# A change to a kernel

A Trainium2 kernel in raw Bass. Each change is traced through the code before it is run; then its result is given, and at the end why.

## The inputs

From the reference program:

~~~python
kernel_name = 'mk_vit_tower_d1_tok_img768_r4_1944f4'
~~~

The reference program's inputs, by name, type and shape:

~~~text
x: float32 [32, 3, 96, 96]
L0_tok_ln1_g: float32 [768]
L0_tok_ln1_b: float32 [768]
L0_tok_Wl: float32 [768, 192]
L0_tok_bl: float32 [192]
L0_tok_ln2_g: float32 [192]
L0_tok_ln2_b: float32 [192]
L0_attn_W_qkv: float32 [192, 576]
L0_attn_b_qkv: float32 [576]
L0_attn_W_out: float32 [192, 192]
L0_attn_b_out: float32 [192]
L0_ffn_w_router: float32 [192, 8]
L0_ffn_wi: float32 [8, 192, 768]
L0_ffn_wo: float32 [8, 768, 192]
~~~

## The kernel

This version passes the check below. Parts that the changes do not touch are left out, as marked.

~~~python
from contextlib import ExitStack
import concourse.bass as bass
from concourse import mybir
ALU = mybir.AluOpType
ACT = mybir.ActivationFunctionType
AX = mybir.AxisListType
F32 = mybir.dt.float32
F32R = mybir.dt.float32r
BF16 = mybir.dt.bfloat16
P = 128
B, C_IN, IMG = 32, 3, 96
PATCH = 16
SIDE = IMG // PATCH
T = SIDE * SIDE
N = B * T
NT = N // P
D_PATCH = PATCH * PATCH * C_IN
KJ = D_PATCH // P
D = 192
DH = D // 2
DT = D - P
HEADS, HD = 12, 16
H6 = DH // HD
HG = HEADS // H6
H3 = 3
G3 = HEADS // H3
PAIRS = B // 2
QROWS = 64 + T
NE = 8
GROUPS = 8
S = N // GROUPS
CAP = max(int(2 * 1.25 * S / NE), 4)
SLOTS = GROUPS * CAP
FF = 768
FM = FF // P
GP = GROUPS // 2
PS = 2 * CAP
PTOK = 2 * S
SHIFT = P - (2 * P - S)
ROWS = B // 2 * SIDE
QI = 8
NQ = B // QI
CHUNK = QI * T
QP = QI // 2
EPS = 1e-5
NEG = -1e30
LG = 256
LATE = NQ // 4 * 3 * QP - 1
assert all((LATE + i - 4 + 1) * 2 * T >= (i + 1) * P for i in range(NT))
assert SHIFT == S - P and NT == GROUPS + 1 and ROWS == DH
TABLES = 16 + NT
R_LSH, R_PICK2, R_SLOTBF = 2, 11, 21
def build(nc, x, ln1_g, ln1_b, Wl, bl, ln2_g, ln2_b, W_qkv, b_qkv, W_out, b_out, w_router, wi, wo, out, taps=None):
    v_dram = nc.dram_tensor("v_scratch", (N, D), F32, kind="Internal").ap()
    with ExitStack() as ctx:
        def sb(name, shape, dt=F32, where=ctx):
            return where.enter_context(nc.sbuf_tensor(name, shape, dt))
        def sem(name):
            return ctx.enter_context(nc.semaphore(name))
        bank = [ctx.enter_context(nc.psum_tensor(f"bank{i}", [P, 512], F32)) for i in range(8)]
# ... lines 61 to 65 left out
        minus_half = sb("minus_half", [P, NT])
# ... lines 67 to 71 left out
        moments = sb("moments", [P, NT, 2])
        rstd = sb("rstd", [P, NT])
        wr_sb = sb("wr_sb", [DH, 2, NE])
        wout_sb = sb("wout_sb", [DH, 2, D])
        bout_bc = sb("bout_bc", [P, D])
# ... lines 77 to 79 left out
        before = sb("before", [P, NT, P], BF16)
# ... lines 81 to 103 left out
            k_tmp = sb("k_tmp", [DH, 3, CHUNK], where=r2)
# ... lines 105 to 108 left out
            k_diag = sb("k_diag", [DH, 2, HG, H6, CHUNK], where=r2)
# ... lines 110 to 113 left out
            head_rows = sb("head_rows", [DH, H6], where=r2)
# ... lines 115 to 123 left out
                pmom = sb("pmom", [ROWS, 2, SIDE, 2], where=r4)
# ... lines 125 to 164 left out
        wl_in, aff_in, bias_in, wq_in, wo_in, bqk_in = sem("wl_in"), sem("aff_in"), sem("bias_in"), sem("wq_in"), sem("wo_in"), sem("bqk_in")
        wi_in = [sem(f"wi_in{i}") for i in range(2)]
        consts, vones, tables, scratch = sem("consts"), sem("vones"), sem("tables"), sem("scratch")
        bank_set = sem("bank_set")
        pstat_done, pmom_done, prstd_done, pshift_done, pnorm_act, pnorm_dve = (sem(s) for s in ("pstat_done", "pmom_done", "prstd_done", "pshift_done", "pnorm_act", "pnorm_dve"))
        pt_made, pt_act, pt_dve = sem("pt_made"), sem("pt_act"), sem("pt_dve")
        emb_made, emb_out = sem("emb_made"), sem("emb_out")
        st_done, mo_done, var_done, rstd_done = sem("st_done"), sem("mo_done"), sem("var_done"), sem("rstd_done")
        centred, norm_done, gain_done = sem("centred"), sem("norm_done"), sem("gain_done")
        aT_made, aT_done = sem("aT_made"), sem("aT_done")
        v_made, v_out, v_stored, v_loaded, v_ready = sem("v_made"), sem("v_out"), [sem(f"v_stored{i}") for i in range(3)], [sem(f"v_loaded{i}") for i in range(2)], sem("v_ready")
        masks = sem("masks")
        qk_made, q_out, k_out, k_ready = sem("qk_made"), sem("q_out"), sem("k_out"), sem("k_ready")
        sc_made, sm_masked, sm_max, sm_shift, p_done = sem("sc_made"), sem("sm_masked"), sem("sm_max"), sem("sm_shift"), sem("p_done")
        pT_made, pT_done, o_made, rs_done, o_done, oT_made, oT_done = (sem(s) for s in ("pT_made", "pT_done", "o_made", "rs_done", "o_done", "oT_made", "oT_done"))
        wout_made, res1 = sem("wout_made"), sem("res1")
        lg_made, route, ex_done, prio_made, slotT_made, slotT_done, ahi_done, alo_done = (sem(s) for s in ("lg_made", "route", "ex_done", "prio_made", "slotT_made", "slotT_done", "ahi_done", "alo_done"))
        d01_done, disp_made, ein_act, ein_dve, gate_made, gate_done = (sem(s) for s in ("d01_done", "disp_made", "ein_act", "ein_dve", "gate_made", "gate_done"))
        whi_done, wlo_done = sem("whi_done"), sem("wlo_done")
# ... lines 184 to 186 left out
        def y_bank(e, q, k):
            return bank[(6, 0, 2, 6)[q] + k if e == NE - 1 else 6 + k]
        LAST_BANKS = (4, 5, 0, 1)
        BATCHES = [range(0, 4), range(4, NT)]
        LN_SETS = [("emb", t, BATCHES[t]) for t in range(2)]
        ctx.enter_context(nc.allow_non_contiguous_dma("row-sized runs"))
        block = ctx.enter_context(nc.Block())
        def patch_unit(u):
            t, w, j = u // (2 * KJ), u // KJ % 2, u % KJ
            src = bank[u % 4][:, 0:3 * ROWS].rearrange("p (w r) -> p w r", w=3)
            dst = pT[:, j, t * ROWS * SIDE:(t + 1) * ROWS * SIDE].rearrange("p (r w) -> p w r", w=SIDE)[:, 3 * w:3 * w + 3, :]
            gain, bias = (v[:, j % 2, j // 2:j // 2 + 1] for v in (g1_sb, b1_sb))
            return src, dst, gain, bias
        @block.sync
        def _(sp):
            xv = x.rearrange("(t b) c (h q) w -> t c b h (q w)", t=2, q=PATCH)
            for t in range(2):
                for c in range(C_IN):
                    sp.dma_start(xin[:, t, c * PATCH:(c + 1) * PATCH, :, :], xv[t, c]).then_inc(x_in[t][c], 16)
                if t == 0:
                    sp.dma_start(wl_sb[:], Wl.rearrange("(f n c) e -> n f c e", f=2, c=C_IN)).then_inc(wl_in, 16)
            for dst, src in ((bl_bc, bl), (g2_bc, ln2_g), (b2_bc, ln2_b), (bv_bc, b_qkv[2 * D:3 * D])):
                sp.dma_start(dst[:], src.rearrange("(o n) -> o n", o=1).to_broadcast([P, D])).then_inc(bias_in, 16)
            for i in range(2):
                sp.dma_start(bqk_sb[:, i, :], b_qkv[i * D:(i + 1) * D].rearrange("(g p) -> p g", g=HG)).then_inc(bqk_in, 16)
            sp.dma_start(wqkv_sb[:], W_qkv.rearrange("(k p) n -> p k n", k=2)).then_inc(wq_in, 16)
            sp.dma_start(wout_sb[:], W_out.rearrange("(k p) n -> p k n", k=2)).then_inc(wo_in, 16)
            sp.dma_start(wr_sb[:], w_router.rearrange("(k p) n -> p k n", k=2)).then_inc(wo_in, 16)
            sp.dma_start(bout_bc[:], b_out.rearrange("(o n) -> o n", o=1).to_broadcast([P, D])).then_inc(wo_in, 16)
            def store_values(tiles):
                for i in tiles:
                    sp.wait_ge(v_out, i + 1)
                    sp.dma_start(v_dram[i * P:(i + 1) * P, :], v_sb[:, i % 3, :]).then_inc(v_stored[i % 3], 16)
            def load_values(q):
                for i in range(-(-q * CHUNK // P), -(-(q + 1) * CHUNK // P)):
                    sp.wait_ge(v_stored[i % 3], 16 * (i // 3 + 1))
                if q >= 1:
                    sp.wait_ge(v_ready, q)
                vq = v_dram[q * CHUNK:(q + 1) * CHUNK, :].rearrange("(b k) d -> k b d", k=T)
                for r in range(H3):
                    sp.dma_start(v_rep[r * T:(r + 1) * T, :, :], vq).then_inc(v_loaded[q % 2], 16)
            store_values(range(3))
            load_values(0)
            store_values(range(3, NT))
            for q in range(1, NQ):
                load_values(q)
            sp.wait_ge(tables, TABLES)
            for e in range(NE):
                if e >= 2:
                    sp.wait_ge(wlo_done, 2 * (e - 1))
                sp.dma_start(wi_raw[:, e % 2, 0, :], wi[e, 0:P, :]).then_inc(wi_in[e % 2], 16)
                for r in range(2):
                    sp.dma_start(wi_raw[r * DT:(r + 1) * DT, e % 2, 1, :], wi[e, P:D, :]).then_inc(wi_in[e % 2], 16)
                sp.dma_start(wo_raw[:, e % 2, :, :], wo[e].rearrange("(m p) d -> p m d", m=FM)).then_inc(wi_in[e % 2], 16)
            for i in range(NT):
                sp.wait_ge(fin_done, i + 1)
                sp.dma_start(out[i * P:(i + 1) * P, :], a[:, i, :]).then_inc(out_sent, 16)
            sp.wait_ge(out_sent, 16 * NT)
            if taps:
                for nm, ap in taps.items():
                    src = locals_[nm]
                    sp.dma_start(ap, src[:]).then_inc(out_sent, 16)
                sp.wait_ge(out_sent, 16 * (NT + len(taps)))
        locals_ = dict(h=h, a=a, aT=aT, qT=qT, oT=oT, gate=gate, slot=slot, slotT=slotT, y_acc=y_acc, pT=pT, k_diag=k_diag, v_diag=v_diag, ein_hi=ein_hi, probs=probs, sm=sm)
        @block.gpsimd
        def _(gp):
# ... lines 253 to 312 left out
            gp.iota(slot_no[:], pattern=[[64, 2], [1, CAP]], base=1, channel_multiplier=0, allow_small_or_imprecise_dtypes=True).then_inc(tables, 1)
            gp.iota(slot_of_row[:], pattern=[[0, 1]], base=1, channel_multiplier=1, allow_small_or_imprecise_dtypes=True).then_inc(tables, 1)
            gp.memset(second_row[:], 64.0 - CAP).then_inc(tables, 1)
            gp.wait_ge(tables, 9)
            gp.tensor_tensor(ones[:], row_ge[:], col_ge[:], ALU.subtract).then_inc(tables, 1)
            gp.affine_select(out=prev_tile[:], in_=prev_tile[:], compare_op=ALU.is_gt, fill=0.0, base=0,
                             pattern=[[SHIFT, NT], [-1, P]], channel_multiplier=0).then_inc(tables, 1)
            gp.affine_select(out=next_tile[:], in_=next_tile[:], compare_op=ALU.is_ge, fill=0.0, base=0,
                             pattern=[[-SHIFT, NT], [1, P]], channel_multiplier=0).then_inc(tables, 1)
            gp.tensor_copy(parity[:], row_ge[:, :, 0]).then_inc(tables, 1)
            gp.affine_select(out=second_row[:], in_=second_row[:], compare_op=ALU.is_ge, fill=0.0, base=-CAP,
                             pattern=[[0, 1]], channel_multiplier=1).then_inc(tables, 1)
            patch_rstd(1)
            gp.wait_ge(tables, 14)
            gp.tensor_tensor(col_ge[:], ones[:], ones[:], ALU.mult).then_inc(scratch, 1)
            gp.wait_ge(scratch, 2)
            gp.tensor_scalar(same[:], col_ge[:], -1.0, 1.0, ALU.mult, ALU.add).then_inc(scratch, 1)
            gp.wait_ge(scratch, 3)
            gp.affine_select(out=before[:], in_=same[:], compare_op=ALU.is_gt, fill=0.0, base=0,
                             pattern=[[0, NT], [1, P]], channel_multiplier=-1).then_inc(tables, 1)
            gp.tensor_tensor(slot_of_row[:], slot_of_row[:], second_row[:], ALU.add).then_inc(tables, 1)
            for t in range(NT):
                scale, off = (64.0, 0.0) if t % 2 else (-64.0, 64.0)
                gp.tensor_scalar(parity[:, t:t + 1], parity[:, t:t + 1], scale, off, ALU.mult, ALU.add).then_inc(tables, 1)
            for n in range(4):
                tiles = BATCHES[n // 2]
                lo, hi = tiles[0], tiles[-1] + 1
                gp.wait_ge(mo_done, [4, 8, 13, 18][n])
                gp.tensor_scalar(rstd[:, lo:hi], moments[:, lo:hi, 1], EPS, None, ALU.add).then_inc(var_done, 1)
                gp.wait_ge(var_done, n + 1)
                gp.tensor_tensor(rstd[:, lo:hi], rstd[:, lo:hi], minus_half[:, lo:hi], ALU.pow).then_inc(rstd_done, 1)
                if n == 1:
                    for b in range(2 * QI):
                        gp.tensor_copy(v_diag[:, b, :, :, HD], own_head[:, None, :].to_broadcast([H3 * T, G3, H3])).then_inc(vones, 1)
            for q in range(NQ):
                if q >= 2:
                    gp.wait_ge(sc_made, QP * (q - 1))
                for g in range(HG):
                    n = q * HG + g
                    gp.wait_ge(k_out, n + 1)
                    gp.tensor_tensor(k_diag[:, q % 2, g, :, :], k_tmp[:, n % 3, None, :].to_broadcast([DH, H6, CHUNK]),
                                     head_rows[:, :, None].to_broadcast([DH, H6, CHUNK]), ALU.mult).then_inc(k_ready, 1)
                if q >= 2:
                    gp.wait_ge(o_made, QP * (q - 1))
                gp.wait_ge(v_loaded[q % 2], 16 * H3 * (q // 2 + 1))
                for b in range(QI):
                    ins = gp.tensor_tensor(v_diag[:, q % 2 * QI + b, :, :, 0:HD],
                                           v_rep[:, b, :].rearrange("p (g h d) -> p g h d", g=G3, h=H3),
                                           own_head[:, None, :, None].to_broadcast([H3 * T, G3, H3, HD]), ALU.mult)
                ins.then_inc(v_ready, 1)
            def split_up(e):
                s = e % 2
                gp.wait_ge(whi_done, 2 * e + 1)
                gp.tensor_tensor(wi_lo[:, s, :, :], wi_raw[:, s, :, :], wi_hi[:, s, :, :].bitcast(F32), ALU.subtract).then_inc(wlo_done, 1)
            def split_down(e):
                s = e % 2
                gp.wait_ge(whi_done, 2 * e + 2)
                gp.tensor_tensor(wo_lo[:, s, :, :], wo_raw[:, s, :, 0:P], wo_hi[:, s, :, 0:P].bitcast(F32), ALU.subtract)
                gp.tensor_tensor(wo_hi[:, s, :, D:2 * P], wo_raw[:, s, :, P:D], wo_hi[:, s, :, P:D].bitcast(F32), ALU.subtract).then_inc(wlo_done, 1)
            for i in range(NT):
                gp.wait_ge(mo_done, 2 * NT + i + 1)
                gp.tensor_scalar(rstd[:, i:i + 1], moments[:, i, 1:2], EPS, None, ALU.add).then_inc(var_done, 1)
                gp.wait_ge(var_done, 4 + i + 1)
                gp.tensor_tensor(rstd[:, i:i + 1], rstd[:, i:i + 1], minus_half[:, i:i + 1], ALU.pow).then_inc(rstd_done, 1)
                if i == 1:
                    split_up(0)
                if i == 2:
                    split_down(0)
                if i == 4:
                    split_up(1)
# ... lines 383 to 392 left out
        def _(act):
            act.dma_start(g1_sb[:], ln1_g.rearrange("(f n c) -> n f c", f=2, c=C_IN)).then_inc(aff_in, 16)
            act.dma_start(b1_sb[:], ln1_b.rearrange("(f n c) -> n f c", f=2, c=C_IN)).then_inc(aff_in, 16)
            def patch_norm_act(t):
                act.wait_ge(pshift_done, 2 * t + 2)
                if t:
                    act.wait_ge(pt_made, 2 * KJ * t)
                for w in range(SIDE // 2, SIDE):
                    act.activation(xn[:, w, :].rearrange("p (r e) -> p r e", e=PATCH), xin[:, t, :, w, :], ACT.Identity,
                                   bias=pshift[:, t, w:w + 1], scale=prstd[:, t, w:w + 1]).then_inc(pnorm_act, 1)
            def patches_out(t, w):
                for u in range(KJ * (2 * t + w), KJ * (2 * t + w + 1), 2):
                    src, dst, gain, bias = patch_unit(u)
                    act.wait_ge(pt_made, u + 1)
                    act.activation(dst, src, ACT.Identity, bias=bias, scale=gain).then_inc(pt_act, 1)
            act.wait_ge(consts, 8)
            act.activation(act_warm[:], minus_half[:, 0:1], ACT.Identity)
            act.wait_ge(aff_in, 32)
            patch_norm_act(0)
            patches_out(0, 0)
            patches_out(0, 1)
            patch_norm_act(1)
            patches_out(1, 0)
            patches_out(1, 1)
            def transposed_out(i):
                act.wait_ge(aT_made, i + 1)
                act.activation(aT[:, :, i * P:(i + 1) * P], bank[6 + i % 2][0:DH, 0:2 * P].rearrange("p (k n) -> p k n", k=2),
                               ACT.Copy).then_inc(aT_done, 1)
            for i in BATCHES[0]:
                transposed_out(i)
            act.wait_ge(bqk_in, 32)
            def key_out(n):
                act.wait_ge(qk_made, 2 * n + 2)
                if n >= 3:
                    act.wait_ge(k_ready, n - 2)
                act.activation(k_tmp[:, n % 3, :], bank[7][0:DH, 0:CHUNK], ACT.Identity,
                               bias=bqk_sb[:, 1, n % HG:n % HG + 1]).then_inc(k_out, 1)
            def round_up_weights(e):
                s = e % 2
                act.wait_ge(wi_in[s], 16 * 4 * (e // 2 + 1))
                if e >= 2:
                    act.wait_ge(up_made, FM * (e - 1))
                act.activation(wi_hi[:, s, :, :], wi_raw[:, s, :, :], ACT.Copy).then_inc(whi_done, 1)
            def round_down_weights(e):
                s = e % 2
                if e >= 2:
                    act.wait_ge(down_made, e - 1)
                act.activation(wo_hi[:, s, :, 0:D], wo_raw[:, s, :, :], ACT.Copy).then_inc(whi_done, 1)
            def late_transposed(i):
                act.wait_ge(aT_made, NT + i + 1)
                act.activation(aT[:, :, i * P:(i + 1) * P], bank[7][0:DH, 0:2 * P].rearrange("p (k n) -> p k n", k=2), ACT.Copy).then_inc(aT_done, 1)
            for n in range(HG):
                key_out(n)
            for i in BATCHES[1]:
                transposed_out(i)
            for step in range(PAIRS + 4):
                p = step - 1
                if 0 <= p < PAIRS:
                    act.wait_ge(sm_shift, p + 1)
                    if p >= 2:
                        act.wait_ge(pT_made, p - 1)
                    act.activation(probs[:, p % 2, :, :], sm[:, p % 2, :, :], ACT.Exp, scale=HD ** -0.5).then_inc(p_done, 1)
                p = step - 2
                if 0 <= p < PAIRS:
# ... lines 457 to 459 left out
                    act.activation(probsT[:, p % 2, :, :], bank[2 + p % 2][0:H3 * T, 0:G3 * QROWS].rearrange("p (g q) -> p g q", g=G3),
                                   ACT.Copy).then_inc(pT_done, 1)
                p = step - 4
                if 0 <= p < PAIRS:
# ... lines 464 to 490 left out
            def eo_high(e):
                for r in range(2):
                    act.wait_ge(eo_made, 2 * e + r + 1)
                    if e >= 1:
                        act.wait_ge(y_made, 2 * GP * e)
                    if e == 0 and r == 0:
                        act.wait_ge(gate_done, 1)
                    for q in (2 * r, 2 * r + 1):
                        act.activation(eo_split[:, q, 0:D], bank[4 + r][0:PS, q % 2 * D:(q % 2 + 1) * D], ACT.Copy,
                                       scale=gate_slot[:, GP * e + q:GP * e + q + 1]).then_inc(eohi_done, 1)
            for e in range(NE):
# ... lines 502 to 515 left out
                for k in range(2):
                    act.activation(eoT[:, k, :], bank[2 + k][:, 0:SLOTS], ACT.Copy).then_inc(eoT_done, 1)
            eo_high(NE - 1)
        @block.tensor
        def _(pe):
            pe.wait_ge(consts, 12)
            pe.wait_ge(bank_set, 3)
            def embed(i):
                for j in range(KJ):
                    mm = pe.matmul(bank[(4 + i) % 8][:, 0:D], pT[:, j, i * P:(i + 1) * P], wl_sb[:, j % 2, j // 2, :],
                                   start=(j == 0), stop=(j == KJ - 1))
                mm.then_inc(emb_made, 1)
            for t in range(2):
                for v in range(2 * KJ):
                    u = 2 * KJ * t + v
                    j, w = v % KJ, v // KJ
                    if j == 0:
                        pe.wait_ge((pnorm_dve, pnorm_act)[w], SIDE // 2 * (t + 1))
                    if u >= 4:
                        pe.wait_ge(pt_act if u % 2 == 0 else pt_dve, (u - 4) // 2 + 1)
                    for k in range(3):
                        src = xn[:, 3 * w + k, j * P:(j + 1) * P]
                        mm = pe.transpose(bank[u % 4][:, k * ROWS:(k + 1) * ROWS], src, identity[0:ROWS, 0:ROWS])
                    mm.then_inc(pt_made, 1)
                pe.wait_ge(pt_act, KJ * (t + 1))
                pe.wait_ge(pt_dve, KJ * (t + 1))
                pe.wait_ge(wl_in, 16)
                for i in BATCHES[t]:
                    if i >= 8:
                        pe.wait_ge(emb_out, i - 7)
                    embed(i)
            def transpose_norm(i):
                pe.wait_ge(norm_done, [*range(4 + 1, 8 + 1), *range(13 + 1, 18 + 1)][i])
                if i >= 2:
                    pe.wait_ge(aT_done, i - 1)
                if i == 4:
                    pe.wait_ge(q_out, HG)
                    pe.wait_ge(k_out, HG)
                for k in range(2):
                    mm = pe.transpose(bank[6 + i % 2][0:DH, k * P:(k + 1) * P], a[:, i, k * DH:(k + 1) * DH], identity[:])
                mm.then_inc(aT_made, 1)
            def values(i):
                pe.wait_ge(aT_done, i + 1)
                if i == 0:
                    pe.wait_ge(wq_in, 16)
                if i >= 2:
                    pe.wait_ge(v_out, i - 1)
                for k in range(2):
                    mm = pe.matmul(bank[4 + i % 2][:, 0:D], aT[:, k, i * P:(i + 1) * P], wqkv_sb[:, k, 2 * D:3 * D], start=(k == 0), stop=(k == 1))
                mm.then_inc(v_made, 1)
            def project(n):
                q, g = n // HG, n % HG
                for i in range(2):
                    if n == 0:
                        pe.wait_ge(aT_done, len(BATCHES[0]))
                    else:
                        pe.wait_ge(k_out if i else q_out, n)
                    if n == HG:
                        pe.wait_ge(aT_done, NT)
# ... lines 575 to 583 left out
            def late_project(i):
                if i == 0:
                    pe.wait_ge(wo_in, 48)
                    pe.wait_ge(q_out, HG * NQ)
                    pe.wait_ge(k_out, HG * NQ)
                pe.wait_ge(oT_done, min(PAIRS, -(-(i + 1) * P // (2 * T))))
                if i:
                    pe.wait_ge(res1, i)
                for k in range(2):
                    mm = pe.matmul(bank[6][:, 0:D], oT[0:DH, k, i * P:(i + 1) * P], wout_sb[:, k, :], start=(k == 0), stop=(k == 1))
                mm.then_inc(wout_made, 1)
            def late_transpose(i):
                pe.wait_ge(norm_done, 2 * NT + i + 1)
                if i:
                    pe.wait_ge(aT_done, NT + i)
                for k in range(2):
                    mm = pe.transpose(bank[7][0:DH, k * P:(k + 1) * P], a[:, i, k * DH:(k + 1) * DH], identity[:])
                mm.then_inc(aT_made, 1)
            def logits(i):
                pe.wait_ge(aT_done, NT + i + 1)
                for k in range(2):
                    mm = pe.matmul(bank[7][:, LG + i * NE:LG + (i + 1) * NE], aT[:, k, i * P:(i + 1) * P], wr_sb[:, k, :], start=(k == 0), stop=(k == 1))
                mm.then_inc(lg_made, 1)
# ... lines 607 to 612 left out
            for step in range(PAIRS + 4):
                p = step
                if p < PAIRS:
                    if p % QP == 0:
                        pe.wait_ge(q_out, HG * (p // QP + 1))
                        pe.wait_ge(k_ready, HG * (p // QP + 1))
                    if p >= 2:
                        pe.wait_ge(sm_masked, p - 1)
                    for b in range(2):
                        tok = (2 * p + b) % QI * T
                        s = p // QP % 2
                        for g in range(HG):
                            mm = pe.matmul(bank[p % 2][64 * b:64 * b + T, g * H6 * T:(g + 1) * H6 * T], qT[:, s, g, tok:tok + T],
                                           k_diag[:, s, g, :, tok:tok + T], start=True, stop=True)
                    mm.then_inc(sc_made, 1)
                if step % QP < HG and step // QP + 1 < NQ:
                    project((step // QP + 1) * HG + step % QP)
# ... lines 630 to 639 left out
                if 0 <= p < PAIRS:
                    pe.wait_ge(pT_done, p + 1)
                    if p % QP == 0:
                        pe.wait_ge(v_ready, p // QP + 1)
                    if p == 0:
                        pe.wait_ge(v_out, NT)
                        pe.wait_ge(vones, 2 * QI)
                    if p >= 1:
                        pe.wait_ge(o_done, p)
# ... lines 649 to 708 left out
            def gates_to_slots(q):
                for e in range(NE):
                    n = 2 * (GP * e + q)
                    mm = pe.matmul(bank[6][0:PS, n:n + 2], gate_rows[:, e, q * PS:(q + 1) * PS], sum_halves[:, e, :], start=True, stop=True)
                mm.then_inc(gate_made, 1)
            def transpose_out(e):
                pe.wait_ge(eoT_done, 2 * e + 2)
                for r in range(2):
                    pe.wait_ge(comb_done, GP * (e + 1))
                    for gg in range(2):
                        rows = slice((2 * r + gg) * PS, (2 * r + gg + 1) * PS)
                        pe.transpose(bank[4 + r][0:PS, gg * D:gg * D + P], eoT[:, 0, rows], identity[:])
                        mm = pe.matmul(bank[4 + r][0:PS, gg * D + P:(gg + 1) * D], eoT[:, 1, rows], fold[:], start=True, stop=True)
                    mm.then_inc(eo_made, 1)
            def slots_bc(e, q):
                n = GP * e + q
                if e == 0 and q == 0:
                    pe.wait_ge(slotT_done, 2)
                if q >= 2:
                    pe.wait_ge(comb_done, n - 1)
                elif e >= 1:
                    pe.wait_ge(eolo_done, GP * e)
                    pe.wait_ge(eohi_done, GP * e)
                pe.matmul(bank[4 + q % 2][0:PS, 0:PTOK], pick[:, e, :], slotT[:, q * PTOK:(q + 1) * PTOK], start=True, stop=True).then_inc(bc_made, 1)
# ... lines 733 to 781 left out
                    def tail_columns():
                        return pe.matmul(bank[3][:, 0:SLOTS], wo_hi[:, s, m, P:2 * P], hid_hi[:, m, :], start=(m == 0), stop=(m == FM - 1))
# ... lines 784 to 796 left out
            def back_to_tokens(i):
                pe.wait_ge(y_done, 2 * GP * (NE - 1) + 2 * -(-(i + 1) * P // PTOK))
                if i >= 4:
                    pe.wait_ge(fin_done, i - 3)
                elif i < 2:
                    pe.wait_ge(eolo_done, GP * NE)
                b = LAST_BANKS[i % 4]
                pe.transpose(bank[b][:, 0:P], y_acc[:, 0, i * P:(i + 1) * P], identity[:])
                mm = pe.matmul(bank[b][:, P:D], y_acc[:, 1, i * P:(i + 1) * P], fold[:], start=True, stop=True)
                mm.then_inc(yt_made, 1)
# ... lines 807 to 814 left out
        def _(dve):
            def normalize(i, src, dst, n):
                dve.tensor_scalar(dst, src, moments[:, i, 0:1], rstd[:, i:i + 1], ALU.subtract, ALU.mult).then_inc(norm_done, 1)
            def statistics(tiles, n0):
                for n, i in enumerate(tiles):
                    dve.bn_stats(stats[:, i, :], h[:, i, :]).then_inc(st_done, 1)
                for n, i in enumerate(tiles):
                    dve.wait_ge(st_done, n0 + n + 1)
                    dve.bn_aggr(moments[:, i, :], stats[:, i, :]).then_inc(mo_done, 1)
            def channel_stats(t, c, ws):
                for w in ws:
                    if w == ws[0]:
                        dve.wait_ge(x_in[t][c], 16)
                    dve.bn_stats(pstats[:, t, w, c, :], xin[:, t, c * PATCH:(c + 1) * PATCH, w, :]).then_inc(pstat_done, 1)
            def patch_moments(t, ws):
                for w in ws:
                    dve.wait_ge(pstat_done, SIDE * (C_IN * t + 2) + w + 1)
                    dve.bn_aggr(pmom[:, t, w, :], pstats[:, t, w, :, :]).then_inc(pmom_done, 1)
            def patch_norm(t):
                dve.wait_ge(prstd_done, 4 * t + 2)
                if t:
                    dve.wait_ge(pt_made, KJ * (2 * t - 1))
                dve.wait_ge(pmom_done, SIDE * t + SIDE // 2)
                for w in range(SIDE // 2):
                    dve.tensor_scalar(xn[:, w, :].rearrange("p (r e) -> p r e", e=PATCH), xin[:, t, :, w, :], pmom[:, t, w, 0:1], prstd[:, t, w:w + 1], ALU.subtract, ALU.mult).then_inc(pnorm_dve, 1)
            def add_bias(i):
                dve.wait_ge(emb_made, i + 1)
                dve.tensor_tensor(h[:, i, :], bank[(4 + i) % 8][:, 0:D], bl_bc[:], ALU.add).then_inc(emb_out, 1)
            def embedded(t, between):
# ... lines 844 to 858 left out
                for n in range(w):
                    between(2, n)
                dve.wait_ge(rstd_done, 2 * t + 2)
                for n, i in enumerate(tiles):
                    normalize(i, h[:, i, :], a[:, i, :], 0)
                    between(3, n)
            def value_out(i):
                dve.wait_ge(v_made, i + 1)
                if i >= 3:
                    dve.wait_ge(v_stored[i % 3], 16 * (i // 3))
                dve.tensor_tensor(v_sb[:, i % 3, :], bank[4 + i % 2][:, 0:D], bv_bc[:], ALU.add).then_inc(v_out, 1)
            def query_out(n):
                q, g = n // HG, n % HG
                if n == 0:
                    dve.wait_ge(bqk_in, 32)
                dve.wait_ge(qk_made, 2 * n + 1)
                if q >= 2:
                    dve.wait_ge(sc_made, QP * (q - 1))
                dve.tensor_scalar(qT[:, q % 2, g, :], bank[6][0:DH, 0:CHUNK], bqk_sb[:, 0, g:g + 1], None, ALU.add).then_inc(q_out, 1)
            def patch_out(u):
                src, dst, gain, bias = patch_unit(u)
                dve.wait_ge(pt_made, u + 1)
                dve.tensor_scalar(dst, src, gain, bias, ALU.mult, ALU.add).then_inc(pt_dve, 1)
            for i in (0, 1, 4):
                dve.memset(bank[i][:], 1.0).then_inc(bank_set, 1)
            left, right = range(0, SIDE // 2), range(SIDE // 2, SIDE)
            for c in range(C_IN):
                for ws in (left, right):
                    channel_stats(0, c, ws)
                    if c == C_IN - 1:
                        patch_moments(0, ws)
            patch_norm(0)
            dve.wait_ge(aff_in, 32)
            for n, u in enumerate(range(1, 2 * KJ, 2)):
                patch_out(u)
                channel_stats(1, n // 2, (left, right)[n % 2])
                if n // 2 == C_IN - 1:
                    patch_moments(1, (left, right)[n % 2])
            patch_norm(1)
            for u in range(2 * KJ + 1, 4 * KJ, 2):
                patch_out(u)
            dve.wait_ge(bias_in, 64)
            for i in BATCHES[0]:
                add_bias(i)
            embedded(0, lambda stage, n: add_bias(4 + n) if stage == 2 else None)
            add_bias(NT - 1)
            def first_values_and_queries(stage, n):
                todo = {(0, 2): (value_out, 0), (0, 4): (value_out, 1), (1, 2): (value_out, 2), (1, 4): (value_out, 3),
                        (2, 0): (query_out, 0), (3, 1): (query_out, 1)}
                if (stage, n) in todo:
                    f, k = todo[stage, n]
                    f(k)
            embedded(1, first_values_and_queries)
            for i in BATCHES[1]:
                value_out(i)
            def late_residual(i):
                dve.wait_ge(wout_made, i + 1)
                dve.wait_ge(gain_done, i + 1)
                dve.tensor_tensor(h[:, i, :], bank[6][:, 0:D], h[:, i, :], ALU.add).then_inc(res1, 1)
                dve.wait_ge(res1, i + 1)
                statistics([i], 2 * NT + i)
            def late_normalize(i):
                dve.wait_ge(rstd_done, 4 + i + 1)
                normalize(i, h[:, i, :], a[:, i, :], 0)
            dve.wait_ge(masks, 8)
            for step in range(PAIRS + 4):
                p = step
                if p < PAIRS:
                    s = p % 2
                    dve.wait_ge(sc_made, p + 1)
                    if p >= 2:
                        dve.wait_ge(p_done, p - 1)
                    dve.tensor_tensor(sm[:, s, :, :], bank[s][0:QROWS, 0:HEADS * T].rearrange("p (h k) -> p h k", h=HEADS),
                                      causal[:, None, :].to_broadcast([QROWS, HEADS, T]), ALU.add).then_inc(sm_masked, 1)
                    dve.wait_ge(sm_masked, p + 1)
                    dve.tensor_reduce(smax[:, s, :], sm[:, s, :, :], AX.X, ALU.max).then_inc(sm_max, 1)
                    dve.wait_ge(sm_max, p + 1)
                    dve.tensor_tensor(sm[:, s, :, :], sm[:, s, :, :], smax[:, s, :, None].to_broadcast([QROWS, HEADS, T]), ALU.subtract).then_inc(sm_shift, 1)
                if step % QP < HG and step // QP + 1 < NQ:
                    query_out((step // QP + 1) * HG + step % QP)
                p = step - 3
                if 0 <= p < PAIRS:
# ... lines 941 to 944 left out
                    dve.wait_ge(rs_done, p + 1)
                    if p >= 2:
                        dve.wait_ge(oT_made, p - 1)
                    dve.tensor_tensor(o_sb[:, s, :, :], o[:, :, 0:HD], rsum[:, s, :, None].to_broadcast([QROWS, HEADS, HD]), ALU.mult).then_inc(o_done, 1)
                if step >= LATE + 1:
                    late_normalize(step - LATE - 1)
                if step == LATE - 1:
                    dve.wait_ge(wo_in, 48)
                if 0 <= step - LATE + 1 < NT:
                    i = step - LATE + 1
                    dve.tensor_tensor(h[:, i, :], h[:, i, :], bout_bc[:], ALU.add).then_inc(gain_done, 1)
                if step >= LATE:
                    late_residual(step - LATE)
            late_normalize(NT - 1)
            count = [0]
            def link(ins):
                count[0] += 1
                ins.then_inc(route, 1)
                dve.wait_ge(route, count[0])
            def bc(ap):
                return ap[:, :, None].to_broadcast([P, NT, NE])
            exp_bc = expert_no[:, None, :].to_broadcast([P, NT, NE])
            dve.wait_ge(lg_made, NT)
            dve.wait_ge(tables, TABLES)
            logit = bank[7][:, LG:LG + NT * NE].rearrange("p (t e) -> p t e", t=NT)
            link(dve.tensor_reduce(top[:, 0, :], logit, AX.X, ALU.max))
# ... lines 971 to 995 left out
            def ein_last(g):
                dve.wait_ge(disp_made, 4 * g + 3)
                dve.tensor_copy(ein_tail[:, :, g * CAP:(g + 1) * CAP],
                                bank[4 * (g % 2) + 2][:, 0:NE * CAP].rearrange("p (e c) -> p e c", e=NE)).then_inc(ein_dve, 1)
# ... lines 1000 to 1013 left out
            def eo_low(e):
                for r in range(2):
                    dve.wait_ge(eohi_done, GP * e + 2 * r + 2)
                    for q in (2 * r, 2 * r + 1):
                        for src, dst in (((P, D), (D, 2 * P)), ((0, P), (2 * P, 3 * P))):
                            ins = dve.scalar_tensor_tensor(eo_split[:, q, dst[0]:dst[1]], bank[4 + r][0:PS, q % 2 * D + src[0]:q % 2 * D + src[1]],
                                                           gate_slot[:, GP * e + q:GP * e + q + 1], eo_split[:, q, src[0]:src[1]].bitcast(F32),
                                                           ALU.mult, ALU.subtract)
                        ins.then_inc(eolo_done, 1)
            def add_y(e, q):
                for k in range(2):
                    n = 2 * (GP * e + q) + k
                    dve.wait_ge(y_made, n + 1)
                    dst = y_acc[:, k, q * PTOK:(q + 1) * PTOK]
                    if e == 0:
                        dve.tensor_copy(dst, bank[6 + k][:, 0:PTOK]).then_inc(y_done, 1)
                    else:
                        dve.wait_ge(y_done, n + 1 - 2 * GP)
                        dve.tensor_tensor(dst, y_bank(e, q, k)[:, 0:PTOK], dst, ALU.add).then_inc(y_done, 1)
            def slot_rows(e, q):
                n = GP * e + q
                dve.wait_ge(bc_made, n + 1)
                if e >= 2:
                    dve.wait_ge(y_made, 2 * GP * (e - 2) + 2 * q + 2)
                dve.tensor_scalar(comb[:, e % 2, q, :], bank[4 + q % 2][0:PS, 0:PTOK], slot_of_row[:], None, ALU.is_equal).then_inc(comb_done, 1)
# ... lines 1039 to 1054 left out
            def finish(i):
                dve.wait_ge(yt_made, i + 1)
                dve.tensor_tensor(a[:, i, :], bank[LAST_BANKS[i % 4]][:, 0:D], h[:, i, :], ALU.add).then_inc(fin_done, 1)
# ... lines 1058 to 1067 left out
_NAMES = ["x", "L0_tok_ln1_g", "L0_tok_ln1_b", "L0_tok_Wl", "L0_tok_bl", "L0_tok_ln2_g", "L0_tok_ln2_b",
          "L0_attn_W_qkv", "L0_attn_b_qkv", "L0_attn_W_out", "L0_attn_b_out", "L0_ffn_w_router", "L0_ffn_wi", "L0_ffn_wo"]
def kernel(**inputs):
# ... lines 1071 to 1075 left out
    for name in _NAMES:
        arrays[name] = np.ascontiguousarray(inputs[name])
        args.append(nc.dram_tensor(name, arrays[name].shape, F32, kind="ExternalInput").ap())
    out = nc.dram_tensor("out", (N, D), F32, kind="ExternalOutput").ap()
# ... lines 1080 to 1083 left out
~~~

## The check

Each version is built for the chip and then run in the instruction-level simulator with its race detector on. The run must end, and the outputs must be finite and agree with the reference within bounds. A version can fail by a data race, a semaphore race, a deadlock, NaN or inf, wrong values, a read of memory that it has not written, or a refusal by the build. The simulator fills memory that was never written with NaN and refuses most reads of bytes that still belong to an earlier tile. The race detector takes semaphore waits and drains, with what follows from them, as order. Queue order serves between TensorE's matmuls and transposes, except in the row-tile case below; on another engine it does not order a compute instruction's write after an earlier compute instruction's read, whatever the distance. It also counts as data races, when nothing orders them, two engines on one PSUM bank and 32-partition quadrant, reads included; two matmuls from different row tiles of one tiling mode into one bank and quadrant; and two Pool instructions in which different Q7 cores both read or both write the same 16 partitions, the cores being counted from each operand's start partition. A wait on an engine's compute instruction covers its earlier compute instructions. Most reads of SBUF or PSUM bytes last written under another tensor's name are refused, padding included.

## Change 1, to the kernel above

~~~diff
--- before.py
+++ after.py
@@ -22,6 +22,7 @@
 HEADS, HD = 12, 16
 H6 = DH // HD
 HG = HEADS // H6
+KP = 4
 H3 = 3
 G3 = HEADS // H3
 PAIRS = B // 2
@@ -44,6 +45,7 @@
 QP = QI // 2
 EPS = 1e-5
 NEG = -1e30
+STATS_BETWEEN = 1
 LG = 256
 LATE = NQ // 4 * 3 * QP - 1
 assert all((LATE + i - 4 + 1) * 2 * T >= (i + 1) * P for i in range(NT))
@@ -174,7 +176,7 @@
         aT_made, aT_done = sem("aT_made"), sem("aT_done")
         v_made, v_out, v_stored, v_loaded, v_ready = sem("v_made"), sem("v_out"), [sem(f"v_stored{i}") for i in range(3)], [sem(f"v_loaded{i}") for i in range(2)], sem("v_ready")
         masks = sem("masks")
-        qk_made, q_out, k_out, k_ready = sem("qk_made"), sem("q_out"), sem("k_out"), sem("k_ready")
+        qk_made, k_ready_act, q_out, k_out, k_ready = sem("qk_made"), sem("k_ready_act"), sem("q_out"), sem("k_out"), sem("k_ready")
         sc_made, sm_masked, sm_max, sm_shift, p_done = sem("sc_made"), sem("sm_masked"), sem("sm_max"), sem("sm_shift"), sem("p_done")
         pT_made, pT_done, o_made, rs_done, o_done, oT_made, oT_done = (sem(s) for s in ("pT_made", "pT_done", "o_made", "rs_done", "o_done", "oT_made", "oT_done"))
         wout_made, res1 = sem("wout_made"), sem("res1")
@@ -197,6 +199,14 @@
             dst = pT[:, j, t * ROWS * SIDE:(t + 1) * ROWS * SIDE].rearrange("p (r w) -> p w r", w=SIDE)[:, 3 * w:3 * w + 3, :]
             gain, bias = (v[:, j % 2, j // 2:j // 2 + 1] for v in (g1_sb, b1_sb))
             return src, dst, gain, bias
+        UNITS = range(4 * KJ)
+        dve_units = [u for u in UNITS if u % 2 or u == 0]
+        act_units = [u for u in UNITS if u not in dve_units]
+        def wait_unit_out(pe, u):
+            if u in dve_units:
+                pe.wait_ge(pt_dve, dve_units.index(u) + 1)
+            else:
+                pe.wait_ge(pt_act, act_units.index(u) + 1)
         @block.sync
         def _(sp):
             xv = x.rearrange("(t b) c (h q) w -> t c b h (q w)", t=2, q=PATCH)
@@ -344,22 +354,36 @@
                 if n == 1:
                     for b in range(2 * QI):
                         gp.tensor_copy(v_diag[:, b, :, :, HD], own_head[:, None, :].to_broadcast([H3 * T, G3, H3])).then_inc(vones, 1)
+            def late_rstd(i):
+                gp.wait_ge(mo_done, 2 * NT + i + 1)
+                gp.tensor_scalar(rstd[:, i:i + 1], moments[:, i, 1:2], EPS, None, ALU.add).then_inc(var_done, 1)
+                gp.wait_ge(var_done, 4 + i + 1)
+                gp.tensor_tensor(rstd[:, i:i + 1], rstd[:, i:i + 1], minus_half[:, i:i + 1], ALU.pow).then_inc(rstd_done, 1)
+            def add_output_bias(n):
+                lo, hi = BATCHES[n][0], BATCHES[n][-1] + 1
+                gp.wait_ge(wo_in, 48)
+                gp.wait_ge(norm_done, (8, 18)[n])
+                gp.tensor_tensor(h[:, lo:hi, :], h[:, lo:hi, :], bout_bc[:, None, :].to_broadcast([P, hi - lo, D]), ALU.add).then_inc(gain_done, 1)
             for q in range(NQ):
                 if q >= 2:
                     gp.wait_ge(sc_made, QP * (q - 1))
                 for g in range(HG):
                     n = q * HG + g
                     gp.wait_ge(k_out, n + 1)
-                    gp.tensor_tensor(k_diag[:, q % 2, g, :, :], k_tmp[:, n % 3, None, :].to_broadcast([DH, H6, CHUNK]),
-                                     head_rows[:, :, None].to_broadcast([DH, H6, CHUNK]), ALU.mult).then_inc(k_ready, 1)
+                    gp.tensor_tensor(k_diag[:, q % 2, g, 0:KP, :], k_tmp[:, n % 3, None, :].to_broadcast([DH, KP, CHUNK]),
+                                     head_rows[:, 0:KP, None].to_broadcast([DH, KP, CHUNK]), ALU.mult).then_inc(k_ready, 1)
                 if q >= 2:
                     gp.wait_ge(o_made, QP * (q - 1))
                 gp.wait_ge(v_loaded[q % 2], 16 * H3 * (q // 2 + 1))
                 for b in range(QI):
+                    if q == NQ - 1 and b == QI // 2:
+                        late_rstd(0)
                     ins = gp.tensor_tensor(v_diag[:, q % 2 * QI + b, :, :, 0:HD],
                                            v_rep[:, b, :].rearrange("p (g h d) -> p g h d", g=G3, h=H3),
                                            own_head[:, None, :, None].to_broadcast([H3 * T, G3, H3, HD]), ALU.mult)
                 ins.then_inc(v_ready, 1)
+                if q in (1, 2):
+                    add_output_bias(q - 1)
             def split_up(e):
                 s = e % 2
                 gp.wait_ge(whi_done, 2 * e + 1)
@@ -369,11 +393,8 @@
                 gp.wait_ge(whi_done, 2 * e + 2)
                 gp.tensor_tensor(wo_lo[:, s, :, :], wo_raw[:, s, :, 0:P], wo_hi[:, s, :, 0:P].bitcast(F32), ALU.subtract)
                 gp.tensor_tensor(wo_hi[:, s, :, D:2 * P], wo_raw[:, s, :, P:D], wo_hi[:, s, :, P:D].bitcast(F32), ALU.subtract).then_inc(wlo_done, 1)
-            for i in range(NT):
-                gp.wait_ge(mo_done, 2 * NT + i + 1)
-                gp.tensor_scalar(rstd[:, i:i + 1], moments[:, i, 1:2], EPS, None, ALU.add).then_inc(var_done, 1)
-                gp.wait_ge(var_done, 4 + i + 1)
-                gp.tensor_tensor(rstd[:, i:i + 1], rstd[:, i:i + 1], minus_half[:, i:i + 1], ALU.pow).then_inc(rstd_done, 1)
+            for i in range(1, NT):
+                late_rstd(i)
                 if i == 1:
                     split_up(0)
                 if i == 2:
@@ -400,8 +421,8 @@
                 for w in range(SIDE // 2, SIDE):
                     act.activation(xn[:, w, :].rearrange("p (r e) -> p r e", e=PATCH), xin[:, t, :, w, :], ACT.Identity,
                                    bias=pshift[:, t, w:w + 1], scale=prstd[:, t, w:w + 1]).then_inc(pnorm_act, 1)
-            def patches_out(t, w):
-                for u in range(KJ * (2 * t + w), KJ * (2 * t + w + 1), 2):
+            def patches_out(t):
+                for u in [u for u in act_units if u // (2 * KJ) == t]:
                     src, dst, gain, bias = patch_unit(u)
                     act.wait_ge(pt_made, u + 1)
                     act.activation(dst, src, ACT.Identity, bias=bias, scale=gain).then_inc(pt_act, 1)
@@ -409,11 +430,9 @@
             act.activation(act_warm[:], minus_half[:, 0:1], ACT.Identity)
             act.wait_ge(aff_in, 32)
             patch_norm_act(0)
-            patches_out(0, 0)
-            patches_out(0, 1)
+            patches_out(0)
             patch_norm_act(1)
-            patches_out(1, 0)
-            patches_out(1, 1)
+            patches_out(1)
             def transposed_out(i):
                 act.wait_ge(aT_made, i + 1)
                 act.activation(aT[:, :, i * P:(i + 1) * P], bank[6 + i % 2][0:DH, 0:2 * P].rearrange("p (k n) -> p k n", k=2),
@@ -421,12 +440,23 @@
             for i in BATCHES[0]:
                 transposed_out(i)
             act.wait_ge(bqk_in, 32)
+            act.wait_ge(scratch, 3)
+            act.wait_ge(tables, TABLES)
             def key_out(n):
                 act.wait_ge(qk_made, 2 * n + 2)
                 if n >= 3:
                     act.wait_ge(k_ready, n - 2)
                 act.activation(k_tmp[:, n % 3, :], bank[7][0:DH, 0:CHUNK], ACT.Identity,
                                bias=bqk_sb[:, 1, n % HG:n % HG + 1]).then_inc(k_out, 1)
+                q = n // HG
+                if n == 0:
+                    act.wait_ge(masks, 8)
+                if q >= 2:
+                    act.wait_ge(sc_made, QP * (q - 1))
+                act.wait_ge(k_out, n + 1)
+                for hh in range(KP, H6):
+                    ins = act.activation(k_diag[:, q % 2, n % HG, hh, :], k_tmp[:, n % 3, :], ACT.Copy, scale=head_rows[:, hh:hh + 1])
+                ins.then_inc(k_ready_act, 1)
             def round_up_weights(e):
                 s = e % 2
                 act.wait_ge(wi_in[s], 16 * 4 * (e // 2 + 1))
@@ -532,13 +562,13 @@
                     if j == 0:
                         pe.wait_ge((pnorm_dve, pnorm_act)[w], SIDE // 2 * (t + 1))
                     if u >= 4:
-                        pe.wait_ge(pt_act if u % 2 == 0 else pt_dve, (u - 4) // 2 + 1)
+                        wait_unit_out(pe, u - 4)
                     for k in range(3):
                         src = xn[:, 3 * w + k, j * P:(j + 1) * P]
                         mm = pe.transpose(bank[u % 4][:, k * ROWS:(k + 1) * ROWS], src, identity[0:ROWS, 0:ROWS])
                     mm.then_inc(pt_made, 1)
-                pe.wait_ge(pt_act, KJ * (t + 1))
-                pe.wait_ge(pt_dve, KJ * (t + 1))
+                for u in (2 * KJ * (t + 1) - 2, 2 * KJ * (t + 1) - 1):
+                    wait_unit_out(pe, u)
                 pe.wait_ge(wl_in, 16)
                 for i in BATCHES[t]:
                     if i >= 8:
@@ -616,6 +646,7 @@
                     if p % QP == 0:
                         pe.wait_ge(q_out, HG * (p // QP + 1))
                         pe.wait_ge(k_ready, HG * (p // QP + 1))
+                        pe.wait_ge(k_ready_act, HG * (p // QP + 1))
                     if p >= 2:
                         pe.wait_ge(sm_masked, p - 1)
                     for b in range(2):
@@ -889,13 +920,17 @@
                         patch_moments(0, ws)
             patch_norm(0)
             dve.wait_ge(aff_in, 32)
-            for n, u in enumerate(range(1, 2 * KJ, 2)):
+            todo = [(c, w) for c in range(C_IN) for w in range(SIDE)]
+            for u in [u for u in dve_units if u < 2 * KJ]:
                 patch_out(u)
-                channel_stats(1, n // 2, (left, right)[n % 2])
-                if n // 2 == C_IN - 1:
-                    patch_moments(1, (left, right)[n % 2])
+                for c, w in [todo.pop(0) for _ in range(STATS_BETWEEN)]:
+                    channel_stats(1, c, [w])
+            for c, w in todo:
+                channel_stats(1, c, [w])
+                if c == C_IN - 1:
+                    patch_moments(1, [w])
             patch_norm(1)
-            for u in range(2 * KJ + 1, 4 * KJ, 2):
+            for u in [u for u in dve_units if u >= 2 * KJ]:
                 patch_out(u)
             dve.wait_ge(bias_in, 64)
             for i in BATCHES[0]:
@@ -913,7 +948,7 @@
                 value_out(i)
             def late_residual(i):
                 dve.wait_ge(wout_made, i + 1)
-                dve.wait_ge(gain_done, i + 1)
+                dve.wait_ge(gain_done, 1 if i in BATCHES[0] else 2)
                 dve.tensor_tensor(h[:, i, :], bank[6][:, 0:D], h[:, i, :], ALU.add).then_inc(res1, 1)
                 dve.wait_ge(res1, i + 1)
                 statistics([i], 2 * NT + i)
@@ -948,11 +983,6 @@
                     dve.tensor_tensor(o_sb[:, s, :, :], o[:, :, 0:HD], rsum[:, s, :, None].to_broadcast([QROWS, HEADS, HD]), ALU.mult).then_inc(o_done, 1)
                 if step >= LATE + 1:
                     late_normalize(step - LATE - 1)
-                if step == LATE - 1:
-                    dve.wait_ge(wo_in, 48)
-                if 0 <= step - LATE + 1 < NT:
-                    i = step - LATE + 1
-                    dve.tensor_tensor(h[:, i, :], h[:, i, :], bout_bc[:], ALU.add).then_inc(gain_done, 1)
                 if step >= LATE:
                     late_residual(step - LATE)
             late_normalize(NT - 1)
~~~

### Trace

**1. The diff in order.**
- Adds `KP = 4` and `STATS_BETWEEN = 1`.
- Adds semaphore `k_ready_act`.
- Adds `dve_units`, `act_units` and `wait_unit_out`, which redistribute the 24 patch units over banks 0-3, `pT`, `pt_act` and `pt_dve`.
- Pool: adds `late_rstd` and `add_output_bias` (`h`, `bout_bc`, `gain_done`). `k_diag` is written only for heads 0:4. `late_rstd(0)` moves inside the last value loop.
- ACT: `patches_out(t)`, new waits on `scratch` and `tables`, and `k_diag` heads 4:6 written from `k_tmp` and `head_rows`.
- PE: waits on unit outputs and on `k_ready_act`.
- DVE: `channel_stats` and `patch_moments` for t=1 are reordered, `gain_done` thresholds change, and the bias add and its `wo_in` wait are removed.

Numbers used: KJ=6, SIDE=6, HG=2, H6=6, QP=4, NQ=4, PAIRS=16, NT=9, CHUNK=288, LATE=11.

**2. Patch units.** `dve_units` is 0,1,3,5,...,23 (13 units) and `act_units` is 2,4,...,22 (11 units). DVE handles u<12 as 0,1,3,5,7,9,11, then 13,...,23. ACT handles 2,...,10, then 12,...,22. Both list orders match program order, so `index(u)+1` is the exact count. PE at u=4 waits `pt_dve`>=1 (unit 0). At u=5 it waits `pt_dve`>=2, at u=6 `pt_act`>=1 (unit 2), at u=12 unit 8 with `pt_act`>=4, and at u=16 unit 12 with `pt_act`>=6. So bank u%4 is never rewritten while it is being read.

**3. Do the two end-of-half waits cover all of `pT`?** At t=0 they name units 10 and 11: `pt_act`>=5 and `pt_dve`>=7. At t=1 they name units 22 and 23: 11 and 13. A wait on an engine's compute instruction covers its earlier compute instructions, so every unit of the half is included. Could this stall? PE unit 6 needs `pnorm_act`>=3, and ACT issues `patch_norm_act(0)` before its units. `patch_norm_act(1)` needs `pt_made`>=12. Unit 11 needs only unit 7 out, and that is DVE's fifth unit. No cycle forms.

**4. Statistics for t=1.** `todo` has 18 entries, channel by channel. Seven DVE units pop seven of them: c=0 w=0..5, and c=1 w=0. Eleven remain, and all six c=2 entries are among them, so each `patch_moments(1, [w])` runs. It waits `pstat_done`>= 6*5+w+1 = 31+w. The c=2, w statistic is increment 18+12+w+1 = 31+w, an exact match. `ws[0]` is always w, so each call waits for `x_in[1][c]`. `pmom_done` still rises 7..12 in w order. The waits of `patch_rstd` are left out, but the counts they could meet keep the same meaning. `patch_norm(1)` waits `pmom_done`>=9, which arrives.

**5. ACT's share of `k_diag`: inputs and legality.** `act.activation(k_diag[...hh, :], k_tmp[...], ACT.Copy, scale=head_rows[:, hh:hh+1])` reads SBUF and writes SBUF with a per-partition scale. The Trainium skill's ScalarE page allows a `[P,1]` pointer scale, and `eo_high` uses the same form. `act.wait_ge(k_out, n + 1)` orders the read after ACT's own write of `k_tmp`. `head_rows` is made in omitted Pool lines. None of the printed Pool code writes it, and waiting for the last `tables` increment (25) covers all Pool setup before that. Pool covers heads 0..3 and ACT heads 4 and 5, so no hole is left.

**6. Is ACT's own reuse of `k_tmp` ordered?** `key_out(n)` rewrites slot n%3, which ACT itself read for n-3. `k_ready`>=n-2 speaks only for Pool, and ACT queue order does not order a write after a read. A chain runs through PE.
- n=3: `project(3)` is issued at step 1, after PE waited `k_ready_act`>=2 at p=0. Unit 0 is covered.
- n=4 and n=5: issued at steps 4 and 5, after `k_ready_act`>=4 at p=4. Units 1 and 2 are covered.
- n=6 and n=7: issued at steps 8 and 9, after >=6. Units 3 and 4 are covered.

ACT's `wait_ge(qk_made, 2*n+2)` then carries that order back.

**7. Reuse of `k_diag` halves.** For q=2 ACT waits `sc_made`>=4, so pairs 0..3 have been scored. For q=3 it waits >=8. PE issues those scores before the projection that `key_out` waits on, so the wait is already met and cannot deadlock. PE reads a half after `k_ready` and `k_ready_act` both reach HG*(p//QP+1). The last increment of each `key_out` covers both heads.

**8. Earlier tenants of the `k_diag` bytes.** ACT now writes them at `key_out(0)`, while Pool formerly wrote after its `mo_done`>=18 wait. PE's `qk_made` follows all transposes and embeds, so reads of `xn` and `pT` are behind it, and `xin` reads precede `pnorm_*`. Pool's scratch reads (`ones`, `col_ge`, `same`) are covered by `scratch`>=3 and `tables`>=25. A DVE-only operand of `embedded(1)` under `k_diag` would not be covered; the layout lines are omitted, and nothing printed shows such an overlap. Those two waits do not block: `transposed_out` of batch 0 already needs `rstd_done`, which Pool gives after the tables.

**9. Pool's bias add.** `add_output_bias(0)` waits `norm_done`>=8 and (1) waits >=18. `transpose_norm` indexes 5..8 and 14..18 for the writes into `a`, so at 8 and at 18 the DVE reads of those `h` tiles are over. `wo_in`>=48 is the full total of three DMAs. Every `h` tile gets the bias once: 0:4, then 4:9. Operands are all F32 SBUF from partition 0, so the Q7 partition split is uniform. DVE waits `gain_done`>=1 for i<4 and >=2 afterwards. The removed code waited i+1 from its first own increment, which implies a zero start; part of `embedded` is omitted and cannot be read for this. The removed DVE `wo_in` wait guarded only the removed `bout_bc` read.

**10. `late_rstd(0)` inside the q=3 values.** Pool blocks on `mo_done`>=19, which comes from DVE's `late_residual(0)` at step 11. That needs `wout_made`>=1, `gain_done`>=1 (given after q=1) and scores up to pair 11. Could PE need Pool's unfinished `v_ready` 4 first? `v_ready`>=4 is needed for the output of p=12, and DVE handles p=12 at step 15. `late_project(0)` needs `oT_done`>=2, `q_out` 8 and `k_out` 8; ACT's `key_out(7)` needs `k_ready`>=5. Pool gave all eight `k_ready` before this loop, so even PE's p=12 score is free. No cycle appears.

**11. Counts after the move.** `var_done` becomes 5 and `rstd_done` 5 for i=0, then the loop continues from i=1. `late_normalize(0)` at step 12 waits 5, and `late_normalize(1)` waits 6. Pool reaches `late_rstd(1)` after four more value multiplies. The final `v_ready` increment still covers all eight of them. `rstd[:,0]` had its old readers on DVE before `mo_done` 19.

**12. Weighing.** No printed line leaves an access unordered, a count short or a buffer unwritten. The riskiest new access is ACT's rewrite of a `k_tmp` slot it has itself read; `pe.wait_ge(k_ready_act, HG * (p // QP + 1))` ahead of `project` closes it. Remaining doubt lies in the omitted layout under `k_diag` and the omitted part of `embedded`. The forecast is a pass.

Verdict before the run: it passes the check (chance of passing: 82 in 100).

### Result

The version passed the check.

## Why change 1 passed

A near version read memory that it had not written, or went out of bounds:

~~~text
RuntimeError: Attempt to read data for sbuf tensor pmom (id: 63) accessed memory that's partially uninitialized
~~~

From that version to this one (the hunks that bear on the fault; 10 others are left out):

~~~diff
--- before.py
+++ after.py
@@ -45,5 +46,5 @@
 EPS = 1e-5
 NEG = -1e30
-STATS_BETWEEN = 2
+STATS_BETWEEN = 1
 LG = 256
 LATE = NQ // 4 * 3 * QP - 1
~~~

The place that breaks most easily is the split of the second half's patch statistics. `todo` holds 18 entries, channel by channel. The loop over `dve_units` below 12 (0, 1, 3, 5, 7, 9, 11) runs seven times and pops `STATS_BETWEEN` entries each time, with no call of `patch_moments`. Only the later `for c, w in todo` loop writes `pmom[:, 1, w, :]`, when `c == C_IN - 1`.

With `STATS_BETWEEN = 1`, seven entries are popped and eleven remain, among them all six of channel 2, so every w gets its `bn_aggr`. With `STATS_BETWEEN = 2`, fourteen are popped, including channel 2 with w = 0 and 1. Only w = 2 to 5 remain, and `pmom[:, 1, 0:2, :]` is never written. `pmom_done` then still reaches 6 + 4 = 10, so `patch_norm(1)`'s wait for 9 passes and does not expose the gap. The message names `pmom` as partially uninitialized. The reader is likely `patch_rstd(1)` or `patch_norm(1)`; the message does not say, and the first is left out.

The deciding rule comes from the check, and the message shows it applied: memory must be written before it is read. Ten other hunks between the near version and this one are not shown; none of change 1's printed Pool and ACT edits writes `pmom`. For the new ACT reads of `k_tmp`, `pe.wait_ge(k_ready_act, HG * (p // QP + 1))` before `project` orders the slot's reuse.

The trace in hindsight. The forecast was right. Step 4 decided it: seven popped, eleven left, all six channel 2 entries among them, so each `patch_moments(1, [w])` runs. Its closing risk was the `k_tmp` slot, which step 6 closes soundly, but the near version broke at the place step 4 checked. Step 5 rested on left-out Pool lines for the writer of `head_rows`, and did not mention the added `act.wait_ge(masks, 8)`. Step 8 rested on the left-out layout under `k_diag`, and step 9 on the left-out part of `embedded`. The pass settles those doubts for the simulator only; a chip run is not run.

To carry over. When a work list is popped a fixed number at a time in one loop and finished in another that alone performs a follow-up write, count the pops and check that every entry triggering that write is left over; a cumulative semaphore threshold can be met although the particular slots were skipped.
